# A change to a kernel

A Trainium2 kernel in raw Bass. Each change is traced through the code before it is run; then its result is given, and at the end why.

## The inputs

From the reference program:

~~~python
kernel_name = 'mk_perceiver_d1_seqx_r2_97bf9a'
~~~

The reference program's inputs, by name, type and shape:

~~~text
x: float32 [4, 128, 512]
ctx_1024: float32 [4, 2048, 512]
fside_BxS2_0: float32 [4, 2048]
mask_BxS2_bk0: bool [4, 2048]
L0_xattn_Wq_w: float32 [512, 512]
L0_xattn_Wq_b: float32 [512]
L0_xattn_Wkv_w: float32 [1024, 512]
L0_xattn_Wkv_b: float32 [1024]
L0_xattn_out_w: float32 [512, 512]
L0_xattn_out_b: float32 [512]
L0_attn_Wq: float32 [512, 512]
L0_attn_bq: float32 [512]
L0_attn_Wk: float32 [512, 512]
L0_attn_bk: float32 [512]
L0_attn_Wv: float32 [512, 512]
L0_attn_bv: float32 [512]
L0_attn_Wo: float32 [512, 512]
L0_attn_bo: float32 [512]
L0_ffn_gate_w: float32 [512, 8]
L0_ffn_w1: float32 [8, 512, 2048]
L0_ffn_w2: float32 [8, 2048, 512]
~~~

## The kernel

This version passes the check below. Parts that the changes do not touch are left out, as marked.

~~~python
import math
from contextlib import ExitStack
import concourse.bass as bass
from concourse import mybir
ALU = mybir.AluOpType
ACT = mybir.ActivationFunctionType
AX = mybir.AxisListType
F32 = mybir.dt.float32
F32R = mybir.dt.float32r
BF16 = mybir.dt.bfloat16
I32 = mybir.dt.int32
U8 = mybir.dt.uint8
P = 128
B, T, D = 4, 128, 512
SK = 2048
H, DH = 16, 32
KC = D // P
NCH = SK // P
NJ = B * NCH
STRIPS = P // DH
E, F = 8, 2048
CAP = 2 * T // E
FC = F // P
HALF = D // 2
NQ = F // D
# ... lines 26 to 37 stand in the diff
        def sem(name):
            return ctx.enter_context(nc.semaphore(name))
        att_w = sb("att_w", [P, 8, KC, D])
        wq_s, wk_s, wv_s, wo_s, sq_s, sk_s, sv_s, so_s = (att_w[:, i] for i in range(8))
        ot_s = att_w[:, 6, 0].rearrange("p (k t) -> p k t", k=KC)
        w_hi = sb("w_hi", [P, SLOTS, KC, D], F32R)
        w_lo = sb("w_lo", [P, SLOTS, KC, D], F32R)
        ctx_hi, ctx_lo = w_hi[:, 0, :, 0:P], w_lo[:, 0, :, 0:P]
        x_s = sb("x_s", [P, B, D])
        norm = sb("norm", [P, B, D])
# ... lines 48 to 55 left out
        cols = sb("cols", [P, 4, KC])
# ... lines 57 to 60 left out
        bias3 = sb("bias3", [P, P], BF16)
# ... lines 62 to 69 left out
        rstd = sb("rstd", [P, B])
        minus_half = sb("minus_half", [P, B])
        shift = sb("shift", [P, B])
# ... lines 73 to 79 left out
        def early(name, shape, dt=F32):
            return attention.enter_context(nc.sbuf_tensor(name, shape, dt))
        tr_hi = early("tr_hi", [P, KC, B * T], F32R)
        tr_lo = early("tr_lo", [P, KC, B * T], F32R)
        big_a = early("big_a", [P, H, P])
        ctx_s = early("ctx_s", [P, KC, P])
# ... lines 86 to 93 left out
        bv_b = early("bv_b", [P, D])
        bo_b = early("bo_b", [P, D])
        start = ExitStack()
        def first(name, shape, dt=F32):
            return start.enter_context(nc.sbuf_tensor(name, shape, dt))
# ... lines 99 to 101 left out
        kb_3 = first("kb_3", [NJ, 3, P], BF16)
        idx = first("idx", [NJ, 8])
        tri = first("tri", [NJ, NJ])
# ... lines 105 to 131 left out
        back = spare[:, 0:E * T].rearrange("p (e t) -> p e t", e=E)
        ps = ctx.enter_context(nc.psum_tensor("ps", [P, 4, 512], F32))
        pk = ctx.enter_context(nc.psum_tensor("pk", [P, 512], F32))
        pv = ctx.enter_context(nc.psum_tensor("pv", [P, 512], F32))
        po = ctx.enter_context(nc.psum_tensor("po", [P, 2, 512], F32))
        banks = [ps[:, 0], ps[:, 1], ps[:, 2], ps[:, 3], pk[:], pv[:], po[:, 0], po[:, 1]]
        gate_total = pv[:, 0:E]
# ... lines 139 to 148 stand in the diff
        act_ok = sem("act_ok"); place_mm = sem("place_mm")
        pick_ok = sem("pick_ok"); table_mm = sem("table_mm"); table_ok = sem("table_ok"); rows_ok = sem("rows_ok")
        ctx_in = sem("ctx_in"); bias_in = sem("bias_in"); ctx_hi_ok = sem("ctx_hi_ok"); ctx_lo_ok = sem("ctx_lo_ok"); k_mm = sem("k_mm"); v_mm = sem("v_mm")
        k_out = sem("k_out"); v_out = sem("v_out"); s_mm = sem("s_mm"); q_staged = sem("q_staged"); q_first = sem("q_first")
        negm_ok = sem("negm_ok"); mdiff_ok = sem("mdiff_ok"); alpha_ok = sem("alpha_ok"); p_ok = sem("p_ok"); pt_mm = sem("pt_mm")
        pt_dve = sem("pt_dve"); pt_act = sem("pt_act"); pv_mm = sem("pv_mm"); ot_out = sem("ot_out"); bt_mm = sem("bt_mm"); summed = sem("summed")
        loop_dve = sem("loop_dve"); total_ok = sem("total_ok")
# ... lines 156 to 161 stand in the diff
        q_mm = sem("q_mm"); q_out = sem("q_out")
        o_mm = sem("o_mm"); o_out = sem("o_out")
        q2_mm = sem("q2_mm"); k2_mm = sem("k2_mm"); v2_mm = sem("v2_mm")
        norm_hi_ok = sem("norm_hi_ok"); norm_lo_ok = sem("norm_lo_ok"); ones_ok = sem("ones_ok"); resid_ok = sem("resid_ok"); first_hi_ok = sem("first_hi_ok"); first_lo_ok = sem("first_lo_ok");  spread_ok = sem("spread_ok")
        q2_act = sem("q2_act"); q2_out = sem("q2_out"); k2_out = sem("k2_out"); v2_out = sem("v2_out")
        s2_mm = sem("s2_mm"); e2_ok = sem("e2_ok"); p2_ok = sem("p2_ok"); pv2_mm = sem("pv2_mm"); pv2_out = sem("pv2_out"); ot2_out = sem("ot2_out"); inv_ok = sem("inv_ok"); inv_mm = sem("inv_mm"); ot_ok = sem("ot_ok")
        o2_mm = sem("o2_mm"); o2_out = sem("o2_out")
        g_mm = sem("g_mm"); gate_mm = sem("gate_mm"); gate_sum_ok = sem("gate_sum_ok"); g_sub = sem("g_sub"); g_exp = sem("g_exp"); g_ok = sem("g_ok"); pt_g = sem("pt_g")
        slot_ok = sem("slot_ok"); slot_mm = sem("slot_mm"); onehot_ok = sem("onehot_ok"); weighted_ok = sem("weighted_ok")
        xin_mm = sem("xin_mm"); xin_dve = sem("xin_dve"); xin_act = sem("xin_act")
        back_mm = sem("back_mm"); back_ok = sem("back_ok")
        raw_in = [sem(f"raw_in{i}") for i in range(2 * NQ)]
        hi_ok = sem("hi_ok"); lo_ok = sem("lo_ok")
        tile_mm = sem("tile_mm")
        x_now_ok = sem("x_now_ok"); xin_hi_ok = sem("xin_hi_ok"); xin_staged = sem("xin_staged"); back_staged = sem("back_staged")
# ... lines 177 to 184 stand in the diff
            return banks[TURN_BANKS[i][b]].rearrange("p (k t) -> p k t", k=KC)
        def sums2(b):
            return banks[7 if b % 2 == 0 else 4]
        OUT_BANKS = [5, 5, 5, 7]
        GATHER_BANKS = [0, 1, 4, 5, 7, 6, 2, 3]
        def gathered(c):
            return banks[GATHER_BANKS[c]].rearrange("p (b e s) -> p b e s", b=2, e=E)
# ... lines 192 to 211 left out
        def w_tile(e, i):
            if i < NQ:
                w = w1[bass.ds(e, 1), :, i * D:(i + 1) * D]
            else:
                w = w2[bass.ds(e, 1), (i - NQ) * D:(i - NQ + 1) * D, :]
# ... lines 217 to 219 left out
                eng.sem_inc(s, 1)
        block = ctx.enter_context(nc.Block())
        @block.sync
# ... lines 223 to 230 stand in the diff
            def load_bias(t):
                j = chunk_j(sp, t)
                sp.wait_ge(s_mm, t + 1)
# ... lines 234 to 247 stand in the diff
                load_chunk(t + 1)
            load_bias(last)
            sp.wait_ge(v_out, last + 1)
# ... lines 251 to 266 stand in the diff
                for i in range(2 * NQ):
                    sp.wait_ge(lo_ok, e * 8 + (i - 7))
                    sp.dma_start(att_w[:, i], w_tile(e, i)).then_inc(raw_in[i], 16)
            for half in range(2):
                cols = slice(half * HALF, (half + 1) * HALF)
                for b in range(B):
                    sp.wait_ge((res_pool, res_ok)[half], b + 1)
                    sp.dma_start(out[b][:, cols], x_s[:, b, cols]).then_inc(stored, 16)
            sp.wait_ge(stored, 32 * B)
# ... lines 276 to 285 stand in the diff
                    g.tensor_tensor(rstd[:, b:b + 1], rstd[:, b:b + 1], minus_half[:, b:b + 1], ALU.pow).then_inc(rstd_ok, 1)
                    pool.wait_ge(rstd_ok, n * B + b + 1)
                    g.tensor_tensor(shift[:, b:b + 1], aggr[:, b, 0:1], rstd[:, b:b + 1], ALU.mult).then_inc(shift_ok, 1)
            def rows_lo(b):
                pool.wait_ge(norm_hi_ok, b + 1)
                g.tensor_tensor(norm_lo[:, b], norm[:, b], norm_hi[:, b], ALU.subtract).then_inc(norm_lo_ok, 1)
            g.memset(ident[:], 0.0).then_inc(pchain, 1)
            g.memset(minus_half[:], -0.5).then_inc(pchain, 1)
            g.memset(tri[:], 1.0).then_inc(pchain, 1)
            g.memset(ones3[:], 1.0).then_inc(pchain, 1)
            g.iota(idx[:, 0:1], pattern=[[0, 1]], base=0, channel_multiplier=1,
                   allow_small_or_imprecise_dtypes=True).then_inc(consts, 1)
            g.iota(slots[:], pattern=[[1, NJ + 1]], base=0, channel_multiplier=0,
                   allow_small_or_imprecise_dtypes=True).then_inc(consts, 1)
            g.iota(iota_s[:], pattern=[[1, CAP]], base=1, channel_multiplier=0,
                   allow_small_or_imprecise_dtypes=True).then_inc(consts, 1)
            pool.wait_ge(pchain, 4)
# ... lines 303 to 309 stand in the diff
            g.memset(v_s[:, :, :, DH:HV], 1.0).then_inc(consts, 1)
# ... lines 311 to 317 stand in the diff
            g.tensor_tensor(kb_m[:], kb_m[:], kb_s[:], ALU.add).then_inc(rows_ok, 1)
            for i in range(3):
                pool.wait_ge(rows_ok, 2 * i + 2)
                g.tensor_copy(kb_3[:, i], kb_m[:]).then_inc(rows_ok, 1)
                if i < 2:
                    pool.wait_ge(rows_ok, 2 * i + 3)
                    g.tensor_tensor(kb_m[:], kb_m[:], kb_3[:, i], ALU.subtract).then_inc(rows_ok, 1)
# ... lines 325 to 331 left out
            for i in range(KC):
                g.tensor_copy(spread[:, i].rearrange("p (j d) -> p j d", d=DH),
                              ident[:].rearrange("p (j d) -> p j d", d=DH)[:, :, i:i + 1].broadcast_to([P, STRIPS, DH])).then_inc(spread_ok, 1)
# ... lines 335 to 368 left out
        def _(act):
            a = nc.scalar
            def split_att(n):
                w, slot, landed = SPLITS[n]
                act.wait_ge(landed, 16)
                a.copy(w_hi[:, slot], w).then_inc(att_hi_ok, 1)
            def transposed(i, b):
                act.wait_ge(tr_mm[i], b + 1)
                a.copy(of_batch(tr_hi, b), turned(i, b)).then_inc(tr_hi_ok[i], 1)
# ... lines 378 to 387 left out
            def turned_out(n):
                act.wait_ge(pv_mm, n)
                a.copy(ot_s[:].rearrange("p k t -> p (k t)"), po[:, 0]).then_inc(ot_out, 1)
            def turned_last(t):
                act.wait_ge(pt_mm, 4 * t + 4)
                a.copy(big_b[:, 3 * KC:4 * KC].rearrange("p h k -> p (h k)"), ps[:, 3]).then_inc(pt_act, 1)
# ... lines 394 to 401 stand in the diff
                    turned_out(t)
                exponents(t, 0)
                exponents(t, 1)
                rescaling(t)
                exponents(t, 2)
                exponents(t, 3)
# ... lines 408 to 438 stand in the diff
                split_chunk(t + 1)
                softmax_chunk(t, True)
            split_chunk(last)
# ... lines 442 to 452 left out
            turned_last(last)
            transposed(2, 0)
            turned_out(last + 1)
# ... lines 456 to 473 stand in the diff
                a.copy(w_hi[:, i], att_w[:, i]).then_inc(hi_ok, 1)
            for c in range(KC):
                act.wait_ge(k2_mm, c + 1)
                a.activation(kt2[:, :, c], ps[:, c].rearrange("p (b t) -> p b t", b=B), ACT.Identity,
                             bias=cols[:, 3, c:c + 1]).then_inc(q2_act, 1)
# ... lines 479 to 486 left out
            def values_copy(b):
                act.wait_ge(pv2_mm, b + 1)
                a.copy(norm[:, b], po[:, 0]).then_inc(ot2_out, 1)
            def attended_hi(b):
                act.wait_ge(ot_ok, b + 1)
                a.copy(of_batch(tr_hi, b), norm[:, b].rearrange("p (k t) -> p k t", k=KC)).then_inc(tr_hi_ok[3], 1)
            def gate_transposed(b):
                act.wait_ge(tr_mm[4], b + 1)
                a.copy(tr_gate[:, b], turned(4, b)).then_inc(tr_hi_ok[4], 1)
# ... lines 496 to 505 left out
            attended_hi(1)
            values_copy(2)
            split_first(3, v2_mm)
# ... lines 509 to 515 stand in the diff
                a.copy(norm_hi[:, b], norm[:, b]).then_inc(norm_hi_ok, 1)
            normed_rows(0)
# ... lines 518 to 533 left out
            def first_hi(c):
                act.wait_ge(xin_mm, c + 1)
                a.copy(first_part(xin_hi, c), gathered(c)[:, :, 0]).then_inc(first_hi_ok, 1)
            def all_experts(c):
                act.wait_ge(first_lo_ok, c + 1)
                a.copy(xin_part(c), gathered(c)).then_inc(xin_act, 1)
# ... lines 540 to 582 left out
            def last_half(half):
                cols = slice(half * HALF, (half + 1) * HALF)
# ... lines 585 to 587 left out
                a.copy(y_hi[:, cols], y_s[:, cols]).then_inc(y_hi_ok, 1)
                for b in range(B):
                    act.wait_ge(summed_up, half * B + b + 1)
                    a.copy(rounded[:, b, cols], ps[:, b, cols]).then_inc(rounded_ok, 1)
# ... lines 592 to 598 left out
        def _(dve):
# ... lines 600 to 605 left out
            def statistics(b, negate=False):
                link(v.bn_stats(stats[:, b], x_s[:, b]))
                link(v.bn_aggr(aggr[:, b], stats[:, b]))
                if negate:
                    negated_mean(b)
# ... lines 611 to 620 stand in the diff
            def split_att(n):
                w, slot, _ = SPLITS[n]
                dve.wait_ge(att_hi_ok, n + 1)
                v.tensor_tensor(w_lo[:, slot], w, w_hi[:, slot], ALU.subtract).then_inc(att_lo_ok, 1)
            def heads(ap):
                return ap.rearrange("p (g j d) -> p j g d", j=STRIPS, d=DH)
            dve.wait_ge(consts, 1)
            link(v.tensor_scalar(idx[:, 2:3], idx[:, 0:1], float(NCH), None, ALU.is_ge))
            for b in range(2, B):
# ... lines 630 to 660 stand in the diff
                                heads(pv[:]), heads(bv_b[:]), ALU.add).then_inc(v_out, 1)
            def split_chunk(t):
                dve.wait_ge(ctx_hi_ok, t + 1)
                v.tensor_tensor(ctx_lo, ctx_s[:], ctx_hi, ALU.subtract).then_inc(ctx_lo_ok, 1)
            def k_evacuate(t):
                dve.wait_ge(k_mm, t + 1)
# ... lines 667 to 690 stand in the diff
                b = chunk_b(dve, t)
                return tensor[:, bass.ds(b, 1)].rearrange("p a n -> p (a n)")
            def by_head(row):
                return row.rearrange("p (c g) -> p g c", c=STRIPS).unsqueeze(3).broadcast_to([P, KC, STRIPS, DH])
            def natural(row):
                return row.rearrange("p (g c d) -> p g c d", g=KC, c=STRIPS)
            def maximum(t, nm, half):
# ... lines 698 to 702 left out
                v.scalar_tensor_tensor(negm[:, hs], mc[:, hs], -1.0, nm[:, hs], ALU.mult, ALU.min).then_inc(negm_ok, 1)
            def moved_maxima(t, nm):
                dve.wait_ge(negm_ok, 2 * t + 2)
                v.tensor_tensor(mdiff[:], negm[:], nm, ALU.subtract).then_inc(mdiff_ok, 1)
                dve.wait_ge(mdiff_ok, t + 1)
                v.tensor_tensor(nm, nm, negm[:], ALU.min)
            def rescale(t, st):
# ... lines 710 to 712 left out
                v.tensor_tensor(natural(st), natural(st), by_head(alpha[:]), ALU.mult).then_inc(loop_dve, 1)
# ... lines 714 to 733 left out
            def attended(b):
                v.tensor_tensor(natural(norm[:, b]), natural(state[:, b]), by_head(norm_c[:, b]), ALU.mult).then_inc(normed[1], 1)
            def chunk(t, before, at_end=False):
# ... lines 737 to 755 left out
                    attended(0)
                turned_probs(t, 2)
# ... lines 758 to 763 stand in the diff
            chunk(prev, prev - 1, at_end=True)
            def cross_output(b):
                dve.wait_ge(o_mm, b + 1)
                ins = v.tensor_tensor(x_s[:, b], x_s[:, b], banks[CROSS_BANKS[b]], ALU.add)
# ... lines 768 to 795 left out
            reciprocals(3, 4)
            attended(3)
# ... lines 798 to 804 stand in the diff
                dst = v_s[:, b].rearrange("p (j g) d -> p j g d", j=STRIPS)[:, :, :, 0:DH]
                dve.wait_ge(v2_mm, b + 1)
                link(v.tensor_tensor(dst, heads(banks[V2_BANKS[b]]), heads(bv_b[:]), ALU.add))
                v.tensor_scalar(dst, dst, LO, HI, ALU.max, ALU.min).then_inc(v2_out, 1)
            dve.wait_ge(in_sb, 32)
            values_out(0)
# ... lines 811 to 817 stand in the diff
                v.tensor_scalar(qt[:, :, c], qt[:, :, c], HI, None, ALU.min).then_inc(q2_out, 1)
# ... lines 819 to 825 stand in the diff
                if c == 1:
                    split_first(0, 2)
# ... lines 828 to 835 left out
            def normalise(b):
                dve.wait_ge(inv_mm, b + 1)
                dve.wait_ge(ot2_out, b + 1)
                v.tensor_tensor(norm[:, b], norm[:, b], sums2(b), ALU.mult).then_inc(pv2_out, 1)
                dve.wait_ge(pv2_out, b + 1)
                v.tensor_scalar(norm[:, b], norm[:, b], LO, HI, ALU.max, ALU.min).then_inc(ot_ok, 1)
            def attended_lo(b):
                dve.wait_ge(tr_hi_ok[3], b + 1)
                v.tensor_tensor(of_batch(tr_lo, b), norm[:, b].rearrange("p (k t) -> p k t", k=KC),
                                of_batch(tr_hi, b), ALU.subtract).then_inc(tr_lo_ok[3], 1)
            def self_bias(b):
                dve.wait_ge(o2_mm, b + 1)
                link(v.tensor_tensor(norm[:, b], banks[OUT_BANKS[b]], bo_b[:], ALU.add))
                v.tensor_scalar(norm[:, b], norm[:, b], LO, HI, ALU.max, ALU.min).then_inc(o2_out, 1)
# ... lines 850 to 954 left out
            def expert(e, more):
# ... lines 956 to 967 left out
                v.tensor_tensor(y_s[:], po[:, 0], gcol[:, bass.ds(e, 1)].broadcast_to([P, D]), ALU.mult).then_inc(y_ok, 1)
                split_lo(e + 1, SLOTS - 1)
                dve.wait_ge(y_hi_ok, e + 1)
                v.tensor_tensor(y_lo[:], y_s[:], y_hi[:], ALU.subtract).then_inc(y_lo_ok, 1)
            def last_half(half):
                cols = slice(half * HALF, (half + 1) * HALF)
                dve.wait_ge(tile_mm, E * 8 - 3 + half)
                dve.wait_ge(y_lo_ok, E - 1)
                v.tensor_scalar(y_s[:, cols], (po[:, 0], pk)[half][:, 0:HALF], gcol[:, E - 1:E], None, ALU.mult).then_inc(y_ok, 1)
                dve.wait_ge(y_hi_ok, E + half)
                v.tensor_tensor(y_lo[:, cols], y_s[:, cols], y_hi[:, cols], ALU.subtract).then_inc(y_lo_ok, 1)
# ... lines 979 to 984 left out
            for b in range(B):
                dve.wait_ge(rounded_ok, B + b + 1)
                v.tensor_tensor(x_s[:, b, HALF:D], x_s[:, b, HALF:D], rounded[:, b, HALF:D], ALU.add).then_inc(res_ok, 1)
        @block.tensor
        def _(pe):
            mm = nc.tensor.matmul
            def k_project(t):
                pe.wait_ge(ctx_in, t * 16 + 16)
# ... lines 993 to 1001 stand in the diff
                    if not isinstance(t, int) or t > 0:
                        pe.wait_ge(v_out, t)
                for c, w in ((ctx_hi, w_hi), (ctx_hi, w_lo), (ctx_lo, w_hi)):
                    ins = mm(pv[:], c[:, k], w[:, 1, k], start=k == 0 and c is ctx_hi and w is w_hi,
                             stop=k == KC - 1 and c is ctx_lo, skip_group_check=True)
# ... lines 1007 to 1013 stand in the diff
            def product(dst, pairs):
                for n, (l, r) in enumerate(pairs):
                    ins = mm(dst, l, r, start=n == 0, stop=n == len(pairs) - 1, skip_group_check=True)
                return ins
            def project_t(slot, dst, done):
                for g in range(KC):
                    cols_g = slice(g * P, (g + 1) * P)
                    product(dst[g], [(w[:, slot, k, cols_g], t[:, k]) for k in range(KC)
                                     for w, t in ((w_hi, tr_hi), (w_lo, tr_hi), (w_hi, tr_lo))]).then_inc(done, 1)
            def project_half(slot, dst, half, done):
                now = slice(half * 2 * T, (half + 1) * 2 * T)
                for g in range(KC):
                    cols_g = slice(g * P, (g + 1) * P)
                    ins = product(dst[g][:, now], [(w[:, slot, k, cols_g], t[:, k, now]) for k in range(KC)
                                                   for w, t in ((w_hi, tr_hi), (w_lo, tr_hi), (w_hi, tr_lo))])
                    if half:
                        ins.then_inc(done, 1)
            def project(slot, b, dst, done):
                now = slice(b * T, (b + 1) * T)
# ... lines 1033 to 1047 stand in the diff
                    pe.wait_ge(q_first, KC)
                else:
                    pe.wait_ge(q_staged, t)
                pe.wait_ge(k_out, t + 1)
                if not isinstance(t, int) or t > 0:
# ... lines 1053 to 1085 left out
            def chunk(t, before, at_end=False):
# ... lines 1087 to 1093 left out
                v_project(t + 1, 2)
                turn_probs(t, 2)
                turn_probs(t, 3)
                v_project(t + 1, 3)
                scores(t + 1)
# ... lines 1099 to 1115 stand in the diff
                chunk(t, True)
            chunk(prev, True, at_end=True)
            def cross_project(b):
                pe.wait_ge(tr_lo_ok[1], b + 1)
                project(2, b, banks[CROSS_BANKS[b]], o_mm)
            def values_project(b):
                pe.wait_ge(tr_lo_ok[2], b + 1)
                project(3, b, banks[V2_BANKS[b]], v2_mm)
            pe.wait_ge(tr_lo_ok[1], 1)
# ... lines 1125 to 1131 stand in the diff
            cross_project(1)
            turn_probs(last, 2)
            turn_probs(last, 3)
            turn_batch(2, 0)
            values(last, at_end=True)
            turn_batch(1, 2)
            values_project(0)
            turn_values(last + 1)
            turn_batch(2, 1)
            cross_project(2)
            turn_batch(1, 3)
# ... lines 1143 to 1156 stand in the diff
                    pe.wait_ge(q2_out, KC)
                    pe.wait_ge(k2_out, KC)
                if b:
                    pe.wait_ge(e2_ok, 2 * b)
                for g in range(KC):
                    for c in range(STRIPS):
# ... lines 1163 to 1185 left out
            def spread_inverse(b):
                pe.wait_ge(inv_ok, b + 1)
                for g in range(KC):
                    ins = mm(sums2(b)[:, g * P:(g + 1) * P], spread[:, g], row_sums, start=True, stop=True, skip_group_check=True)
                ins.then_inc(inv_mm, 1)
            def out_project(b):
# ... lines 1192 to 1198 stand in the diff
                    pe.wait_ge(ot_ok, B - 1)
                project(1, b, banks[OUT_BANKS[b]], o2_mm)
            def turn_gate(b):
                if b == 0:
                    pe.wait_ge(e2_ok, 2 * B)
                if b == B - 1:
                    pe.wait_ge(tr_hi_ok[4], 1)
# ... lines 1206 to 1217 left out
            def gate_project(b):
                pe.wait_ge(tr_hi_ok[4], b + 1)
# ... lines 1220 to 1262 left out
            for c in range(8):
# ... lines 1264 to 1268 left out
                for b in (2 * pair, 2 * pair + 1):
                    for part in (norm_hi, norm_lo):
                        ins = mm(banks[GATHER_BANKS[c]][:, (b % 2) * E * CAP:(b % 2 + 1) * E * CAP], part[:, b, k * P:(k + 1) * P],
                                 onehot[:, b].rearrange("p e s -> p (e s)"), start=part is norm_hi, stop=part is norm_lo,
                                 skip_group_check=True)
# ... lines 1274 to 1313 left out
            def scatter(e):
                pe.wait_ge(back_staged, e + 1)
                pe.wait_ge(y_lo_ok, e + 1)
                first = isinstance(e, int) and e == 0
# ... lines 1318 to 1322 left out
            def last_scatter(half):
                cols = slice(half * HALF, (half + 1) * HALF)
# ... lines 1325 to 1372 left out
                    expert_out(e, q)
            expert(0, None)
            expert(1, 0)
# ... lines 1376 to 1383 stand in the diff
    from concourse.bass_utils import run_bass_kernel_spmd
    a = {k: np.asarray(v) for k, v in inputs.items()}
    def columns(v):
        return v.reshape(KC, P).T
    kv_w, kv_b = a["L0_xattn_Wkv_w"], a["L0_xattn_Wkv_b"]
    laid = {
        "x": a["x"],
# ... lines 1391 to 1402 stand in the diff
    }
    nc = bacc.Bacc("TRN2", target_bir_lowering=False, num_devices=1, dynamic_dma_scratch_size=1024)
    arrays, args = {}, []
    for name in _INS:
        v = np.ascontiguousarray(laid[name])
# ... lines 1408 to 1413 left out
~~~

## The check

Each version is built for the chip and then run in the instruction-level simulator with its race detector on. The run must end, and the outputs must be finite and agree with the reference within bounds. A version can fail by a data race, a semaphore race, a deadlock, NaN or inf, wrong values, a read of memory that it has not written, or a refusal by the build. The simulator fills memory that was never written with NaN and refuses most reads of bytes that still belong to an earlier tile.

## Change 1, to the kernel above

~~~diff
--- before.py
+++ after.py
@@ -26,12 +26,13 @@
 SLOTS = 4
 HV = DH + 1
 MASKED = 1.0e30
+FIRST = NCH - 1
 EPS_LN = 1e-5
 LO, HI = 1e-7, 1.0 - 1e-7
 EXP_LO, EXP_HI = math.exp(LO), math.exp(HI)
 SCALE = DH ** -0.5
-def decoder_layer(nc, x, ctx_t, key_bias, key_mask, wq, bq, wk, bk, wv, bv, wo, bo,
-                  sq, sbq, sk, sbk, sv, sbv, so, sbo, gate, w1, w2, out):
+def decoder_layer(nc, x, ctx_t, key_bias, key_mask, wq, wk, wv, bv, wo, bo, bias_cols,
+                  sq, sk, sv, sbv, so, sbo, gate, w1, w2, out):
     with ExitStack() as ctx:
         def sb(name, shape, dt=F32):
             return ctx.enter_context(nc.sbuf_tensor(name, shape, dt))
@@ -139,10 +140,11 @@
         def logits_of(b):
             return (po[:, 0] if b == B - 1 else ps[:, 0])[:, b * E:(b + 1) * E]
         rows3 = nc.dram_tensor("rows3", [NJ, 3, P], BF16, kind="Internal").ap()
-        in_mask, in_wk, in_wv, in_bo, in_sb, in_gate, in_cols = (sem(f"in_{n}") for n in (
-            "mask", "wk", "wv", "bo", "sb", "gate", "cols"))
+        in_mask, in_wk, in_wv, in_bo, in_sb, in_gate, in_cols, in_bv = (sem(f"in_{n}") for n in (
+            "mask", "wk", "wv", "bo", "sb", "gate", "cols", "bv"))
         in_wq, in_wo, in_sq, in_sk, in_sv, in_so = (sem(f"in_{n}") for n in ("wq", "wo", "sq", "sk", "sv", "so"))
         att_hi_ok = sem("att_hi_ok"); att_lo_ok = sem("att_lo_ok")
+        wq_hi_ok = sem("wq_hi_ok"); wq_lo_ok = sem("wq_lo_ok")
         in_x = [sem(f"in_x{b}") for b in range(B)]
         rows_out = sem("rows_out")
         consts = sem("consts")
@@ -156,6 +158,7 @@
         var_ok = sem("var_ok"); rstd_ok = sem("rstd_ok"); shift_ok = sem("shift_ok")
         dchain = sem("dchain"); pchain = sem("pchain")
         normed = [sem(f"normed{i}") for i in range(5)]
+        normed_fourth = sem("normed_fourth")
         tr_mm = [sem(f"tr_mm{i}") for i in range(5)]
         tr_hi_ok = [sem(f"tr_hi_ok{i}") for i in range(5)]
         tr_lo_ok = [sem(f"tr_lo_ok{i}") for i in range(4)]
@@ -177,8 +180,8 @@
         gelu_ok = sem("gelu_ok"); ht_mm = sem("ht_mm"); ht_hi_ok = sem("ht_hi_ok"); ht_lo_ok = sem("ht_lo_ok")
         y_ok = sem("y_ok"); y_hi_ok = sem("y_hi_ok"); y_lo_ok = sem("y_lo_ok"); sc_mm = sem("sc_mm")
         rounded_ok = sem("rounded_ok"); summed_up = sem("summed_up"); res_ok = sem("res_ok"); res_pool = sem("res_pool"); stored = sem("stored")
-        SPLITS = ((wq_s, 2, in_wq), (wv_s, 1, in_wv), (sv_s, 3, in_sv), (wo_s, 2, in_wo), (sq_s, 1, in_sq), (sk_s, 0, in_sk), (so_s, 1, in_so))
-        TURN_BANKS = [[0, 1, 2, 3], [4, 4, 0, 7], [5, 4, 1, 2], [4] * 4, [1, 2, 3, 1]]
+        SPLITS = ((wv_s, 1, in_wv), (sv_s, 3, in_sv), (wo_s, 2, in_wo), (sq_s, 1, in_sq), (sk_s, 0, in_sk), (so_s, 1, in_so))
+        TURN_BANKS = [[6, 7, 5, 3], [4, 4, 0, 7], [5, 4, 1, 2], [4] * 4, [1, 2, 3, 1]]
         V2_BANKS = [3, 0, 1, 4]
         CROSS_BANKS = [5, 4, 1, 2]
         def turned(i, b):
@@ -223,8 +226,10 @@
         def _(sp):
             for b in range(B):
                 sp.dma_start(x_s[:, b], x[b]).then_inc(in_x[b], 16)
+            sp.dma_start(wk_s, wk.rearrange("(k p) n -> p k n", p=P)).then_inc(in_wk, 16)
+            sp.dma_start(ctx_s[:], ctx_t[FIRST]).then_inc(ctx_in, 16)
             sp.dma_start(wq_s, wq.rearrange("(k p) n -> p k n", p=P)).then_inc(in_wq, 16)
-            sp.dma_start(wk_s, wk.rearrange("(k p) n -> p k n", p=P)).then_inc(in_wk, 16)
+            sp.dma_start(wv_s, wv.rearrange("(k p) n -> p k n", p=P)).then_inc(in_wv, 16)
             def load_chunk(t):
                 j = chunk_j(sp, t)
                 sp.dma_start(ctx_s[:], ctx_t[bass.ds(j, 1)].rearrange("a p k n -> (a p) k n")).then_inc(ctx_in, 16)
@@ -234,14 +239,17 @@
                 row = rows3[bass.ds(j, 1)].rearrange("a r n -> (a r) n")
                 for c in range(STRIPS):
                     sp.dma_start(bias3[c * DH:c * DH + 3, :], row).then_inc(bias_in, 16)
+            sp.wait_ge(consts, 6)
+            sp.wait_ge(rows_ok, 7)
+            for c in range(STRIPS):
+                sp.dma_start(bias3[c * DH:c * DH + 3, :], kb_3[FIRST:FIRST + 1]).then_inc(bias_in, 16)
+            sp.dma_start(rows3, kb_3[:]).then_inc(rows_out, 16)
             last = last_chunk(sp)
-            load_chunk(0)
-            sp.dma_start(wv_s, wv.rearrange("(k p) n -> p k n", p=P)).then_inc(in_wv, 16)
-            sp.wait_ge(rows_ok, 7)
-            sp.dma_start(rows3, kb_3[:]).then_inc(rows_out, 16)
+            sp.wait_ge(k_mm, 1)
+            sp.wait_ge(ctx_lo_ok, 1)
+            load_chunk(1)
             sp.wait_ge(rows_out, 16)
-            sp.wait_ge(consts, 6)
-            with sp.Fori(0, last) as t:
+            with sp.Fori(1, last) as t:
                 load_bias(t)
                 sp.wait_ge(k_mm, t + 1)
                 sp.wait_ge(ctx_lo_ok, t + 1)
@@ -251,16 +259,16 @@
             sp.dma_start(bv_b[:], sbv.partition_broadcast(P)).then_inc(in_sb, 16)
             sp.dma_start(bo_b[:], sbo.partition_broadcast(P)).then_inc(in_sb, 16)
             sp.wait_ge(v_mm, last + 2)
-            sp.wait_ge(att_lo_ok, 4)
+            sp.wait_ge(att_lo_ok, 3)
             for i in range(2 * NQ):
                 if i == 4:
+                    sp.wait_ge(att_lo_ok, 4)
+                if i == 5:
                     sp.wait_ge(att_lo_ok, 5)
-                if i == 5:
-                    sp.wait_ge(att_lo_ok, 6)
                 if i == 6:
                     sp.wait_ge(bt_mm, last + 1)
                 if i == 7:
-                    sp.wait_ge(att_lo_ok, 7)
+                    sp.wait_ge(att_lo_ok, 6)
                 sp.dma_start(att_w[:, i], w_tile(0, i)).then_inc(raw_in[i], 16)
             sp.wait_ge(lo_ok, SLOTS)
             with sp.Fori(1, E) as e:
@@ -276,10 +284,6 @@
         @block.gpsimd
         def _(pool):
             g = nc.gpsimd
-            def inverse_roots(n):
-                for b in range(B):
-                    pool.wait_ge(var_ok, n * B + b + 1)
-                    g.tensor_tensor(rstd[:, b:b + 1], rstd[:, b:b + 1], minus_half[:, b:b + 1], ALU.pow).then_inc(rstd_ok, 1)
             def shifts(n):
                 for b in range(B):
                     pool.wait_ge(var_ok, n * B + b + 1)
@@ -303,7 +307,12 @@
             g.affine_select(out=ident[:], in_=ident[:], compare_op=ALU.not_equal, fill=1.0, base=0,
                             pattern=[[-1, P]], channel_multiplier=1).then_inc(consts, 1)
             g.affine_select(out=tri[:], in_=tri[:], compare_op=ALU.is_gt, fill=0.0, base=0,
-                            pattern=[[1, NJ]], channel_multiplier=-1).then_inc(consts, 1)
+                            pattern=[[1, NJ]], channel_multiplier=-1).then_inc(pchain, 1)
+            pool.wait_ge(pchain, 5)
+            g.affine_select(out=tri[:], in_=tri[:], compare_op=ALU.not_equal, fill=1.0, base=-FIRST,
+                            pattern=[[0, NJ]], channel_multiplier=1).then_inc(pchain, 1)
+            pool.wait_ge(pchain, 6)
+            g.memset(tri[:, FIRST:FIRST + 1], 0.0).then_inc(consts, 1)
             g.memset(bias3[:], 0.0).then_inc(consts, 1)
             g.memset(total[:], 0.0).then_inc(consts, 1)
             g.memset(idx[:, 5:6], 1.0).then_inc(consts, 1)
@@ -311,7 +320,7 @@
             g.memset(state[:], 0.0).then_inc(consts, 1)
             g.memset(neg_max[:], MASKED).then_inc(consts, 1)
             g.memset(ones[:], 1.0).then_inc(ones_ok, 1)
-            inverse_roots(0)
+            shifts(0)
             pool.wait_ge(in_mask, 32)
             g.tensor_scalar(kb_m[:], mask_s[:], 1.0, MASKED, ALU.subtract, ALU.mult).then_inc(rows_ok, 1)
             pool.wait_ge(rows_ok, 1)
@@ -394,8 +403,15 @@
             def turned_second(t):
                 act.wait_ge(pt_mm, 4 * t + 2)
                 a.copy(big_b[:, KC:2 * KC].rearrange("p h k -> p (h k)"), ps[:, 1]).then_inc(pt_act, 1)
+            def normed_first(b):
+                act.wait_ge(shift_ok, b + 1)
+                a.activation(norm[:, b], x_s[:, b], ACT.Identity, bias=shift[:, b:b + 1], scale=rstd[:, b:b + 1]).then_inc(normed[0], 1)
+            def query_split(half):
+                cols_h = slice(half * HALF, (half + 1) * HALF)
+                act.wait_ge(in_wq, 16)
+                a.copy(w_hi[:, 2, :, cols_h], wq_s[:, :, cols_h]).then_inc(wq_hi_ok, 1)
             def normed_cross(b):
-                act.wait_ge(shift_ok, b + 1)
+                act.wait_ge(shift_ok, B + b + 1)
                 a.activation(norm[:, b], x_s[:, b], ACT.Identity, bias=shift[:, b:b + 1], scale=rstd[:, b:b + 1]).then_inc(normed[2], 1)
             def softmax_chunk(t, before):
                 if before:
@@ -408,31 +424,36 @@
                 turned_last(t)
             act.dma_start(mask_s[:], key_mask).then_inc(in_mask, 16)
             act.dma_start(kb_s[:], key_bias).then_inc(in_mask, 16)
-            for i, v in enumerate((bq, bk, sbq, sbk)):
-                act.dma_start(cols[:, i, :], v).then_inc(in_cols, 16)
-            act.dma_start(bv_b[:], bv.partition_broadcast(P)).then_inc(in_cols, 16)
+            act.dma_start(cols[:], bias_cols).then_inc(in_cols, 16)
             def load_att(dst, w, landed):
                 act.dma_start(dst, w.rearrange("(k p) n -> p k n", p=P)).then_inc(landed, 16)
             def split_chunk(t):
                 act.wait_ge(ctx_in, t * 16 + 16)
                 act.wait_ge(v_mm, t + 1)
                 a.copy(ctx_hi, ctx_s[:]).then_inc(ctx_hi_ok, 1)
-            split_att(0)
-            for b in range(B):
-                transposed(0, b)
+            normed_first(0)
+            normed_first(1)
+            transposed(0, 0)
+            transposed(0, 1)
+            normed_first(2)
+            split_chunk(0)
+            transposed(0, 2)
+            query_split(0)
+            transposed(0, 3)
+            query_split(1)
             last = last_chunk(act)
             prev = chunk_before_last(act)
-            split_chunk(0)
             act.dma_start(bo_b[:], bo.partition_broadcast(P)).then_inc(in_bo, 16)
+            act.dma_start(bv_b[:], bv.partition_broadcast(P)).then_inc(in_bv, 16)
             load_att(sv_s, sv, in_sv)
+            split_att(0)
+            load_att(wo_s, wo, in_wo)
             split_att(1)
-            load_att(wo_s, wo, in_wo)
-            split_att(2)
             for dst, w, landed in ((sq_s, sq, in_sq), (sk_s, sk, in_sk), (so_s, so, in_so)):
                 load_att(dst, w, landed)
             act.dma_start(gate_s[:], gate.rearrange("(k p) e -> p k e", p=P)).then_inc(in_gate, 16)
             act.wait_ge(q_mm, KC)
-            split_att(3)
+            split_att(2)
             split_chunk(1)
             softmax_chunk(0, False)
             with act.Fori(1, prev) as t:
@@ -456,18 +477,18 @@
             transposed(1, 2)
             normed_cross(1)
             transposed(2, 1)
-            split_att(4)
+            split_att(3)
             transposed(1, 3)
             normed_cross(2)
             transposed(2, 2)
             normed_cross(3)
             transposed(2, 3)
-            split_att(5)
+            split_att(4)
             for c in range(KC):
                 act.wait_ge(q2_mm, c + 1)
                 a.activation(qt[:, :, c], banks[4 + c].rearrange("p (b t) -> p b t", b=B), ACT.Identity,
                              bias=cols[:, 2, c:c + 1]).then_inc(q2_act, 1)
-            split_att(6)
+            split_att(5)
             def split_first(i, used):
                 act.wait_ge(raw_in[i], 16)
                 act.wait_ge(used, KC)
@@ -509,7 +530,7 @@
             attended_hi(2)
             values_copy(3)
             def normed_rows(b):
-                act.wait_ge(shift_ok, B + b + 1)
+                act.wait_ge(shift_ok, 2 * B + b + 1)
                 a.activation(norm[:, b], x_s[:, b], ACT.Identity, bias=shift[:, b:b + 1], scale=rstd[:, b:b + 1]).then_inc(normed[4], 1)
             def rows_hi(b):
                 act.wait_ge(normed[4], b + 1)
@@ -611,10 +632,10 @@
                 v.tensor_scalar(rstd[:, b:b + 1], aggr[:, b, 1:2], EPS_LN, None, ALU.add).then_inc(var_ok, 1)
             def negated_mean(b):
                 link(v.tensor_scalar(aggr[:, b, 0:1], aggr[:, b, 0:1], -1.0, None, ALU.mult))
-            def normed_batch(i, b):
-                dve.wait_ge(rstd_ok, (i and B) + i // 4 * B + b + 1)
+            def normed_batch(b, done):
+                dve.wait_ge(rstd_ok, b + 1)
                 v.tensor_scalar(norm[:, b], x_s[:, b], aggr[:, b, 0:1], rstd[:, b:b + 1],
-                                ALU.subtract, ALU.mult).then_inc(normed[i], 1)
+                                ALU.add, ALU.mult).then_inc(done, 1)
             def transposed(i, b):
                 dve.wait_ge(tr_hi_ok[i], b + 1)
                 v.tensor_tensor(of_batch(tr_lo, b), turned(i, b), of_batch(tr_hi, b), ALU.subtract).then_inc(tr_lo_ok[i], 1)
@@ -630,31 +651,33 @@
                 link(v.scalar_tensor_tensor(idx[:, 2:3], idx[:, 0:1], float(b * NCH), idx[:, 2:3], ALU.is_ge, ALU.add))
             link(v.scalar_tensor_tensor(idx[:, 1:2], idx[:, 2:3], -float(NCH), idx[:, 0:1], ALU.mult, ALU.add))
             link(v.tensor_scalar(idx[:, 6:7], idx[:, 1:2], float(NCH - 1), None, ALU.is_equal))
+            dve.wait_ge(in_x[0], 16)
+            statistics(0, True)
+            dve.wait_ge(in_x[1], 16)
+            statistics(1, True)
             dve.wait_ge(in_mask, 32)
             link(v.tensor_reduce(idx[:, 3:4], mask_s[:], AX.X, ALU.max))
             v.tensor_tensor(idx[:, 7:8], idx[:, 3:4], idx[:, 6:7], ALU.max).then_inc(act_ok, 1)
-            dve.wait_ge(consts, 11)
-            dve.wait_ge(in_x[0], 16)
-            statistics(0)
-            dve.wait_ge(in_x[1], 16)
-            statistics(1)
+            dve.wait_ge(in_x[2], 16)
+            statistics(2, True)
+            dve.wait_ge(in_x[3], 16)
+            statistics(3, True)
             dve.wait_ge(place_mm, 1)
             link(v.tensor_copy(idx[:, 4:5], pv[0:NJ, 0:1]))
+            dve.wait_ge(consts, 11)
             v.tensor_scalar(pick[:], slots[:], idx[:, 4:5], idx[:, 7:8], ALU.is_equal, ALU.mult).then_inc(pick_ok, 1)
-            dve.wait_ge(in_x[2], 16)
-            statistics(2)
+            normed_batch(3, normed_fourth)
+            transposed(0, 0)
+            transposed(0, 1)
             dve.wait_ge(table_mm, 1)
             n_at = 2 * (NJ + 1)
             v.tensor_copy(table[:, 0:n_at], pv[0:1, 0:n_at]).then_inc(table_ok, 1)
             for i in range(2):
                 v.tensor_scalar(table[:, n_at + i:n_at + i + 1], pv[0:1, n_at:n_at + 1], -1.0 - i, None, ALU.add).then_inc(table_ok, 1)
-            dve.wait_ge(in_x[3], 16)
-            statistics(3)
-            for b in range(B):
-                normed_batch(0, b)
-            split_att(0)
-            for b in range(B):
-                transposed(0, b)
+            def query_split(half):
+                cols_h = slice(half * HALF, (half + 1) * HALF)
+                dve.wait_ge(wq_hi_ok, half + 1)
+                v.tensor_tensor(w_lo[:, 2, :, cols_h], wq_s[:, :, cols_h], w_hi[:, 2, :, cols_h], ALU.subtract).then_inc(wq_lo_ok, 1)
             def v_evacuate(t):
                 dve.wait_ge(v_mm, t + 2)
                 v.tensor_tensor(v_s[:, 0].rearrange("p (j g) d -> p j g d", j=STRIPS)[:, :, :, 0:DH],
@@ -667,24 +690,28 @@
                 v.tensor_tensor(kt_s[:], pk[:].rearrange("p (g k) -> p g k", g=KC),
                                 cols[:, 1].unsqueeze(2).broadcast_to([P, KC, P]), ALU.add).then_inc(k_out, 1)
             split_chunk(0)
-            split_att(1)
-            dve.wait_ge(in_cols, 80)
+            transposed(0, 2)
+            transposed(0, 3)
+            dve.wait_ge(in_cols, 16)
             k_evacuate(0)
+            query_split(0)
+            query_split(1)
+            split_att(0)
             def queries(c):
                 dve.wait_ge(q_mm, c + 1)
                 v.tensor_scalar(q_now[:, c], ps[:, c, 0:T], cols[:, 0, c:c + 1], SCALE, ALU.add, ALU.mult).then_inc(q_first, 1)
                 v.tensor_scalar(qt[:, :, c], ps[:, c].rearrange("p (b t) -> p b t", b=B), cols[:, 0, c:c + 1],
                                 SCALE, ALU.add, ALU.mult).then_inc(q_out, 1)
-            queries(0)
             dve.wait_ge(in_bo, 16)
             for b in range(B):
                 ins = v.tensor_tensor(x_s[:, b], x_s[:, b], bo_b[:], ALU.add)
             link(ins)
+            queries(0)
             queries(1)
-            split_att(2)
             queries(2)
             queries(3)
-            split_att(3)
+            split_att(1)
+            split_att(2)
             last = last_chunk(dve)
             prev = chunk_before_last(dve)
             def running(tensor, t):
@@ -758,6 +785,7 @@
                 add_sums(t)
                 if at_end:
                     attended(1)
+            dve.wait_ge(in_bv, 16)
             chunk(0, None)
             with dve.Fori(1, prev) as t:
                 chunk(t, t - 1)
@@ -798,7 +826,7 @@
             transposed(2, 1)
             cross_output(2)
             transposed(1, 3)
-            split_att(4)
+            split_att(3)
             cross_output(3)
             transposed(2, 2)
             def values_out(b):
@@ -811,7 +839,7 @@
             values_out(1)
             transposed(2, 3)
             values_out(2)
-            split_att(5)
+            split_att(4)
             for c in range(KC):
                 dve.wait_ge(q2_act, c + 1)
                 link(v.tensor_scalar(qt[:, :, c], qt[:, :, c], SCALE, LO, ALU.mult, ALU.max))
@@ -819,7 +847,7 @@
             def split_first(n, i):
                 dve.wait_ge(hi_ok, n + 1)
                 v.tensor_tensor(w_lo[:, i], att_w[:, i], w_hi[:, i], ALU.subtract).then_inc(lo_ok, 1)
-            split_att(6)
+            split_att(5)
             for c in range(KC):
                 dve.wait_ge(q2_act, KC + c + 1)
                 v.tensor_scalar(kt2[:, :, c], kt2[:, :, c], LO, HI, ALU.max, ALU.min).then_inc(k2_out, 1)
@@ -993,9 +1021,14 @@
                 if not isinstance(t, int) or t > 0:
                     pe.wait_ge(k_out, t)
                 for g in range(KC):
-                    for k in range(KC):
-                        ins = mm(pk[:, g * P:(g + 1) * P], wk_s[:, k, g * P:(g + 1) * P], ctx_s[:, k], start=k == 0, stop=k == KC - 1)
+                    ins = k_block(t, g)
                 ins.then_inc(k_mm, 1)
+            def k_block(t, g):
+                if isinstance(t, int) and t == 0:
+                    pe.wait_ge(ctx_in, 16)
+                for k in range(KC):
+                    ins = mm(pk[:, g * P:(g + 1) * P], wk_s[:, k, g * P:(g + 1) * P], ctx_s[:, k], start=k == 0, stop=k == KC - 1)
+                return ins
             def v_project(t, k):
                 if k == 0:
                     pe.wait_ge(ctx_lo_ok, t + 1)
@@ -1007,7 +1040,10 @@
                 if k == KC - 1:
                     ins.then_inc(v_mm, 1)
             def turn_batch(i, b):
-                pe.wait_ge(normed[i], b + 1)
+                if i == 0 and b == B - 1:
+                    pe.wait_ge(normed_fourth, 1)
+                else:
+                    pe.wait_ge(normed[i], b + 1)
                 for k in range(KC):
                     ins = nc.tensor.transpose(turned(i, b)[:, k], norm[:, b, k * P:(k + 1) * P], ident[:])
                 ins.then_inc(tr_mm[i], 1)
@@ -1033,15 +1069,24 @@
                 product(dst, [(t[:, k, now], w[:, slot, k]) for k in range(KC)
                               for w, t in ((w_hi, tr_hi), (w_lo, tr_hi), (w_hi, tr_lo))]).then_inc(done, 1)
             prime(pe, v_mm, s_mm)
-            pe.wait_ge(consts, 11)
+            pe.wait_ge(consts, 8)
             pe.wait_ge(act_ok, 1)
             mm(pv[0:NJ, 0:1], tri[:], idx[:, 7:8], start=True, stop=True).then_inc(place_mm, 1)
+            turn_batch(0, 0)
+            turn_batch(0, 1)
+            pe.wait_ge(in_wk, 16)
+            k_block(0, 0)
             pe.wait_ge(pick_ok, 1)
             mm(pv[0:1, 0:NJ + 1], idx[:, 0:1], pick[:], start=True, stop=True)
             mm(pv[0:1, NJ + 1:2 * (NJ + 1)], idx[:, 2:3], pick[:], start=True, stop=True)
             mm(pv[0:1, 2 * (NJ + 1):2 * (NJ + 1) + 1], idx[:, 7:8], idx[:, 5:6], start=True, stop=True).then_inc(table_mm, 1)
+            k_block(0, 1)
             last = last_chunk(pe)
             prev = chunk_before_last(pe)
+            turn_batch(0, 2)
+            k_block(0, 2)
+            turn_batch(0, 3)
+            k_block(0, 3).then_inc(k_mm, 1)
             def scores(t):
                 pe.wait_ge(bias_in, t * 64 + 64)
                 if isinstance(t, int) and t == 0:
@@ -1099,17 +1144,28 @@
                 if at_end:
                     turn_batch(1, 0)
                 values(t)
-            for b in range(B):
-                turn_batch(0, b)
-            pe.wait_ge(in_wk, 16)
-            k_project(0)
-            pe.wait_ge(tr_lo_ok[0], B)
+            def query_terms(w, t, g, first=False, end=False):
+                for k in range(KC):
+                    ins = mm(banks[g], w[:, 2, k, g * P:(g + 1) * P], t[:, k], start=first and k == 0, stop=end and k == KC - 1,
+                             skip_group_check=True)
+                return ins
+            pe.wait_ge(tr_hi_ok[0], B)
+            for g in range(KC):
+                pe.wait_ge(wq_hi_ok, g // 2 + 1)
+                if g == KC - 1:
+                    pe.wait_ge(tr_lo_ok[0], B)
+                query_terms(w_hi, tr_hi, g, first=True)
+            for g in range(KC):
+                query_terms(w_hi, tr_lo, g)
+            for g in range(KC):
+                pe.wait_ge(wq_lo_ok, g // 2 + 1)
+                query_terms(w_lo, tr_hi, g, end=True).then_inc(q_mm, 1)
             pe.wait_ge(att_lo_ok, 1)
-            project_t(2, banks[0:4], q_mm)
+            v_project(0, 0)
+            pe.wait_ge(q_first, 4)
             pe.wait_ge(q_out, 4)
             scores(0)
-            pe.wait_ge(att_lo_ok, 2)
-            for k in range(KC):
+            for k in range(1, KC):
                 v_project(0, k)
             chunk(0, False)
             with pe.Fori(1, prev) as t:
@@ -1125,7 +1181,7 @@
             turn_batch(1, 1)
             turn_values(last)
             pe.wait_ge(v_out, last + 1)
-            pe.wait_ge(att_lo_ok, 4)
+            pe.wait_ge(att_lo_ok, 3)
             cross_project(0)
             turn_probs(last, 0)
             turn_probs(last, 1)
@@ -1143,14 +1199,14 @@
             values_project(1)
             cross_project(3)
             turn_batch(2, 2)
-            pe.wait_ge(att_lo_ok, 5)
+            pe.wait_ge(att_lo_ok, 4)
             project_half(1, banks[4:8], 0, q2_mm)
             turn_batch(2, 3)
             values_project(2)
             pe.wait_ge(tr_lo_ok[2], B)
             project_half(1, banks[4:8], 1, q2_mm)
             pe.wait_ge(v2_out, B - 1)
-            pe.wait_ge(att_lo_ok, 6)
+            pe.wait_ge(att_lo_ok, 5)
             project_t(0, banks[0:4], k2_mm)
             def scores2(b):
                 if b == 0:
@@ -1192,7 +1248,7 @@
                 if b == 0:
                     pe.wait_ge(gate_sum_ok, 1)
                 pe.wait_ge(tr_lo_ok[3], b + 1)
-                pe.wait_ge(att_lo_ok, 7)
+                pe.wait_ge(att_lo_ok, 6)
                 if b in (1, 2):
                     pe.wait_ge(o2_out, b)
                 if b == B - 1:
@@ -1376,8 +1432,8 @@
             with pe.Fori(2, E - 1) as e:
                 expert(e, e - 1)
             last_expert(E - 1, E - 2)
-_INS = ["x", "ctx_t", "key_bias", "key_mask", "wq", "bq", "wk", "bk", "wv", "bv", "wo", "bo",
-        "sq", "sbq", "sk", "sbk", "sv", "sbv", "so", "sbo", "gate", "w1", "w2"]
+_INS = ["x", "ctx_t", "key_bias", "key_mask", "wq", "wk", "wv", "bv", "wo", "bo", "bias_cols",
+        "sq", "sk", "sv", "sbv", "so", "sbo", "gate", "w1", "w2"]
 def kernel(**inputs):
     import numpy as np
     import concourse.bacc as bacc
@@ -1391,12 +1447,13 @@
         "ctx_t": a["ctx_1024"].reshape(NJ, P, KC, P).transpose(0, 3, 2, 1),
         "key_bias": a["fside_BxS2_0"].reshape(NJ, P),
         "key_mask": a["mask_BxS2_bk0"].reshape(NJ, P),
-        "wq": a["L0_xattn_Wq_w"].T, "bq": columns(a["L0_xattn_Wq_b"]),
-        "wk": kv_w[:D].T, "bk": columns(kv_b[:D]),
+        "wq": a["L0_xattn_Wq_w"].T,
+        "wk": kv_w[:D].T,
         "wv": kv_w[D:].T, "bv": kv_b[D:],
         "wo": a["L0_xattn_out_w"].T, "bo": a["L0_xattn_out_b"],
-        "sq": a["L0_attn_Wq"].T, "sbq": columns(a["L0_attn_bq"]),
-        "sk": a["L0_attn_Wk"].T, "sbk": columns(a["L0_attn_bk"]),
+        "bias_cols": np.stack([columns(v) for v in (a["L0_xattn_Wq_b"], kv_b[:D], a["L0_attn_bq"], a["L0_attn_bk"])], axis=1),
+        "sq": a["L0_attn_Wq"].T,
+        "sk": a["L0_attn_Wk"].T,
         "sv": a["L0_attn_Wv"].T, "sbv": a["L0_attn_bv"],
         "so": a["L0_attn_Wo"].T, "sbo": a["L0_attn_bo"],
         "gate": a["L0_ffn_gate_w"], "w1": a["L0_ffn_w1"], "w2": a["L0_ffn_w2"],
~~~

### Trace

1. The diff in order.
- `FIRST = 15`; the argument list replaces four bias vectors with `bias_cols`.
- New semaphores: `in_bv`, `wq_hi_ok`, `wq_lo_ok`, `normed_fourth`.
- `SPLITS` loses `wq_s`; `TURN_BANKS[0]` becomes `[6, 7, 5, 3]`.
- SP: early wk, FIRST chunk, wq and wv loads; the first `bias3` comes straight from `kb_3`; `rows3` is stored afterwards; the loop starts at 1; `att_lo_ok` waits drop by one.
- Pool: `tri` gains two edits, and `shifts(0)` replaces `inverse_roots(0)`.
- ACT: `normed_first`, `query_split`, one `cols` load, a later `bv_b` load, renumbered splits and `shift_ok` counts.
- DVE: negated statistics, batch 3 normalised, reordered work, an `in_bv` wait.
- PE: `k_block` is interleaved with turns, and the query projection becomes three passes.
- Host: `bias_cols` is stacked.

2. Does the new order still form a permutation? The first select keeps `tri[p,n]=1` for n>p. The second fills 1 where `p - 15 == 0`, and column 15 is then zeroed. `idx[:,6:7]` is 1 wherever the index within the batch is 15, so row 15 is always active through `ALU.max`. Column 15 gives position 0. A column n<15 counts active p<n plus row 15. A column n>15 counted row 15 already. Row 63 stays last. Position 0 is batch 0, so `ps[:, c, 0:T]` in `queries` is the right query slice. The edits are chained by `pchain` 5 and 6. Any later `pchain` wait in the left-out Pool lines cannot be seen.

3. Constant counts. Three iotas make 3, ident 4, the final tri memset 5, bias3 6, total 7, `idx[:,5:6]` 8, v_s 9, state 10, neg_max 11. PE's wait for 8 covers ident, tri and idx. SP's wait for 6 covers bias3. DVE still waits for 11, and PE reads `v_s` only after DVE's `v_out`.

4. First normalisation. DVE links the negated mean, then increments `var_ok`. Pool raises rstd to the power, waits `rstd_ok`, and writes `shift = -mean*rstd`. ACT computes x*rstd+shift; DVE's batch 3 computes (x + -mean)*rstd. The signs agree. `turn_batch(0,3)` waits `normed_fourth`; batches 0 to 2 wait `normed[0]` at 1, 2, 3. `normed_cross` starts at shift 5 and `normed_rows` at 9, matching four increments per round. Could round two overwrite `rstd[:,3]` while Pool forms shift 3? Pool's later `rows_ok` leads through SP and `bias_in` to `scores(0)`, before DVE's second statistics. That closes it.

5. PSUM banks. Turns 0 and 1 use po, and the first attention use of po comes after PE waits `tr_lo_ok[0], B`. Turn 2 uses pv after the table matmuls. DVE reads `pv[0:1, ...]` up to `table_ok` 3, and `last_chunk(pe)` stands between; its body is left out, though it must obtain the table before giving a register. Turn 3 uses ps[:,3]; query g=3 waits `tr_lo_ok[0]` at 4 before its start matmul. `v_project(0,0)` into pv comes after the same wait. The k blocks finish one column group at a time in pk, so a later start clears only bits of finished groups, as the Trainium skill's PSUM page requires.

6. The query sum. Each bank gets start on its first `w_hi*tr_hi` term, then `w_hi*tr_lo`, then `w_lo*tr_hi` with stop. Four banks interleave but share none. Half 0 covers columns 0 to 255, used by g=0,1, hence `g // 2 + 1`. PE waits both hi and lo halves. `w_hi[:,2]` is replaced by wo only after `q_mm >= KC`, and its lo part follows `att_hi_ok` 3.

7. Deadlock walk. DVE publishes four statistics and `act_ok`, which need only DMAs. PE places and turns 0 and 1, which need ACT's normed 1 and 2, which need Pool. DVE publishes pick, normalises batch 3, and takes ACT's transposes 0 and 1. PE's `k_block(0,0)` needs wk and ctx, both issued before SP's first wait; then pick and the table matmuls. DVE writes the table, and PE turns batch 2. ACT reaches `transposed(0, 2)` after `split_chunk(0)`, whose `v_mm >= 1` comes from `prime`. DVE then has `ctx_hi_ok`, transposes 2 and 3, and `k_mm` from `k_block(0, 3)`. ACT's `split_att(2)` waits `q_mm`, and DVE runs all queries before its own `split_att(2)`. No cycle appears.

8. In-place `x_s + bo_b`. DVE adds after `transposed(0, 2)`, whose `tr_hi_ok` follows ACT's `normed_first(2)`; batch 3 was read by DVE itself, and the chain from `normed_fourth` through PE's `turn_batch(0, 3)` and ACT's `transposed(0, 3)` comes back to DVE's own `transposed(0, 3)` before the add. `bv_b` is waited for by `in_bv` before `chunk(0)`, and the later sbv load follows `v_out` last+1. `cols` is one DMA of 16, matching [P, 4, KC] from the stack on axis 1.

9. Loop counts. SP preloads bias 0 and chunks 0 and 1; `Fori(1, last)` loads bias 1 with `s_mm >= 2` (prime plus `scores(0)`), then chunk t+1 after `k_mm` and `ctx_lo_ok` t+1. A middle trip t=2 loads bias 2 and chunk 3. The last trip loads chunk `last`, then `load_bias(last)`. SPLITS counts 3, 4, 5, 6 replace 4, 5, 6, 7 for wo, sq, sk, so on SP and PE.

10. The direct bias load reads `kb_3[FIRST:FIRST+1]`, shape [1,3,128], into a [3,128] destination. Is that legal? Element counts are both 384, and the source takes its partition from dim 0 with rows stepping inside that partition, which the Trainium skill's SBUF page demands. The destination uses three partitions. Whether the builder compares shapes is not printed.

11. Lifetime of `kb_3`. It lives in `start`, whose close is left out. Formerly `bias_in` 64 followed `rows_out`, so chunk 0's softmax came after the `rows3` read. Now the first `bias_in` precedes `sp.wait_ge(rows_out, 16)`. If a buffer written during chunk 0 reuses those bytes, no wait on `rows_out` orders that write after the DMA read. The Trainium skill's DMA page says two DMAs through one engine are not ordered. What occupies the bytes is in the left-out allocation lines, so no collision is shown. The DRAM side is safe: `load_bias(1)` comes after the `rows_out` wait.

12. Weighing. Every printed count, bank handoff and operand closes. Two matters stay open on unseen ground: reuse of `kb_3` bytes before `rows_out` (a possible data race) and the shape difference of the direct DMA (a possible refusal). The riskiest visible new access is the batch-2 turn into pv, closed by `last = last_chunk(pe)`, and after it the ps[:,3] reuse, closed by `pe.wait_ge(tr_lo_ok[0], B)`. The forecast is a pass, with the kb_3 race as the leading alternative.

Verdict before the run: it passes the check (chance of passing: 60 in 100).

### Result

The version passed the check.

## Why change 1 passed

A near version failed with a semaphore race:

~~~text
SemaphoreRace: DVE (I-1093) increments semaphore 159:normed0 from 3 to 4 and is not ordered after PE (I-2125)'s wait for it >= 1, which can be met by Activation (I-476) (incremented it to 1) and also by this update: on hardware the wait may pass after either.
~~~

From that version to this one:

~~~diff
--- before.py
+++ after.py
@@ -159,4 +159,5 @@
         dchain = sem("dchain"); pchain = sem("pchain")
         normed = [sem(f"normed{i}") for i in range(5)]
+        normed_fourth = sem("normed_fourth")
         tr_mm = [sem(f"tr_mm{i}") for i in range(5)]
         tr_hi_ok = [sem(f"tr_hi_ok{i}") for i in range(5)]
@@ -632,8 +633,8 @@
             def negated_mean(b):
                 link(v.tensor_scalar(aggr[:, b, 0:1], aggr[:, b, 0:1], -1.0, None, ALU.mult))
-            def normed_batch(i, b):
+            def normed_batch(b, done):
                 dve.wait_ge(rstd_ok, b + 1)
                 v.tensor_scalar(norm[:, b], x_s[:, b], aggr[:, b, 0:1], rstd[:, b:b + 1],
-                                ALU.add, ALU.mult).then_inc(normed[i], 1)
+                                ALU.add, ALU.mult).then_inc(done, 1)
             def transposed(i, b):
                 dve.wait_ge(tr_hi_ok[i], b + 1)
@@ -666,5 +667,5 @@
             dve.wait_ge(consts, 11)
             v.tensor_scalar(pick[:], slots[:], idx[:, 4:5], idx[:, 7:8], ALU.is_equal, ALU.mult).then_inc(pick_ok, 1)
-            normed_batch(0, 3)
+            normed_batch(3, normed_fourth)
             transposed(0, 0)
             transposed(0, 1)
@@ -1040,5 +1041,8 @@
                     ins.then_inc(v_mm, 1)
             def turn_batch(i, b):
-                pe.wait_ge(normed[i], b + 1)
+                if i == 0 and b == B - 1:
+                    pe.wait_ge(normed_fourth, 1)
+                else:
+                    pe.wait_ge(normed[i], b + 1)
                 for k in range(KC):
                     ins = nc.tensor.transpose(turned(i, b)[:, k], norm[:, b, k * P:(k + 1) * P], ident[:])
~~~

The easiest place to break was the first normalisation, now shared by two engines. ACT's `normed_first(0)` to `normed_first(2)` raise `normed[0]` to 3; DVE normalises batch 3 early, right after `pick`. In the near version DVE's `normed_batch(0, 3)` raised the same semaphore.

In the near version PE waits for `normed[0]` at 1, 2, 3 and 4. DVE's increment is held by `rstd_ok`, `place_mm` and `consts`, none of which follows PE's `turn_batch(0, 0)` or ACT's `normed_first(0)`. So DVE could arrive while ACT's had not, and PE would transpose `norm[:, 0]` before ACT wrote it. The message names that pair: PE's wait for >= 1, met by Activation's increment to 1 and also by DVE's update.

The passing version gives DVE its own semaphore, `normed_batch(3, normed_fourth)`, and PE takes it only for the fourth batch: `if i == 0 and b == B - 1: pe.wait_ge(normed_fourth, 1)`. Then `normed[0]` has one producer, whose counts 1, 2, 3 stand for batches 0, 1, 2 in program order.

The deciding rule comes from the message: an increment able to meet a wait meant for another must be ordered after that wait, or after the increments that the wait counted. In the kernel before the change all four increments of `normed[0]` came from DVE in batch order.

The trace in hindsight. The forecast was right. Step 4 decided it: "`turn_batch(0,3)` waits `normed_fourth`; batches 0 to 2 wait `normed[0]` at 1, 2, 3", though it never says that two producers on one semaphore was the danger. One detail is false: step 7 says the statistics and `act_ok` "need only DMAs", but DVE first passes `dve.wait_ge(consts, 1)`, and `act_ok` is computed from the `idx` that Pool's `g.iota` writes; Pool issues that iota before any wait of its own, so the deadlock walk still holds. Steps 2, 5 and 11 rested partly on left-out lines: Pool's later `pchain` waits, the body of `last_chunk`, and what reuses the bytes of `kb_3`. The run settles the doubts of steps 10 and 11 as far as the check goes: the build took the direct `bias3` load and no race over `kb_3` was reported. The simulator's pass settles nothing about the chip.

To carry over. When a change splits one batch loop between two engines, check that each counted semaphore still has a single producer, or that every foreign increment is ordered after the earlier waits it could meet, or after the increments that those waits counted.
